# A change to a kernel

A Trainium2 kernel in Tile for eight cores. Each change is traced through the code before it is run; then its result is given, and at the end why.

## The inputs

From the reference program:

~~~python
kernel_name = 'mk_macaron_d1_jaxref_r8_f08bbd'
~~~

The reference program's inputs, by name, type and shape, before any split over the cores:

~~~text
L0_attn_x: bfloat16 [16, 256, 256]
L0_attn_Wq: bfloat16 [2048, 256]
L0_attn_Wk: bfloat16 [512, 256]
L0_attn_Wv: bfloat16 [512, 256]
L0_attn_Wo: bfloat16 [256, 2048]
L0_attn_qn_w: bfloat16 [128]
L0_attn_kn_w: bfloat16 [128]
L0_ffn_gate_w: bfloat16 [256, 768]
L0_ffn_up_w: bfloat16 [256, 768]
L0_ffn_down_w: bfloat16 [768, 256]
L0_ffn_gate_scale: bfloat16 [768]
L0_ffn_up_scale: bfloat16 [768]
L0_ffn_down_scale: bfloat16 [256]
~~~

## The kernel

This version passes the check below.

~~~python
import numpy as np
import ml_dtypes
import concourse.bass as bass
import concourse.tile as tile
from concourse import mybir
BF = mybir.dt.bfloat16
F32 = mybir.dt.float32
ALU = mybir.AluOpType
ACT = mybir.ActivationFunctionType
PSUM = bass.MemoryType.PSUM
D = 256
T = 256
HD = 128
NH = 16
NKV = 4
I = 768
NIT = I // 128
LN_EPS = 1e-5
RMS_EPS = 1e-6
def input_shard_spec():
    r = ("core_a", "core_b", "hbm")
    return {
        "L0_attn_x": (r, None, None),
        "L0_attn_Wq": (r, None),
        "L0_attn_Wk": (("core_a", "core_b"), "hbm"),
        "L0_attn_Wv": (("core_a", "core_b"), "hbm"),
        "L0_attn_Wo": (None, r),
        "L0_ffn_gate_w": (None, r),
        "L0_ffn_up_w": (None, r),
        "L0_ffn_down_w": (None, r),
        "L0_ffn_down_scale": (r,),
    }
def _tables():
    inv = 1.0 / 10000.0 ** (np.arange(0, HD, 2, dtype=np.float32) / HD)
    fr = np.arange(T, dtype=np.float32)[:, None] * inv[None, :]
    emb = np.concatenate([fr, fr], axis=-1)
    sgn = np.where(np.arange(HD) < 64, -1.0, 1.0).astype(np.float32)
    cs = np.stack([np.cos(emb).T, sgn[:, None] * np.sin(emb).T], axis=1)
    ident = np.eye(HD, dtype=np.float32)
    p = np.arange(128)[:, None]
    q = np.arange(64)[None, :]
    m = ((p >= q) & (p <= q + 64)).astype(np.float32)
    m0 = (p <= q).astype(np.float32)
    mask = np.stack([m0, m, m, m], axis=1)
    neg = np.ascontiguousarray((mask.transpose(2, 1, 0) - 1.0) * 1e30)
    b = ml_dtypes.bfloat16
    return (cs.astype(np.float32), ident.astype(b), mask.astype(b), neg.astype(b))
def kernel(tc, ins, outs):
    nc = tc.nc
    V, S, G, PE, SP = nc.vector, nc.scalar, nc.gpsimd, nc.tensor, nc.sync
    x, Wq, Wk, Wv, Wo = (ins["L0_attn_" + n] for n in ("x", "Wq", "Wk", "Wv", "Wo"))
    out = outs[0]
    csn, cmn, mkn, ngn = _tables()
    cs_d = nc.inline_tensor(csn, name="cs_tab")
    cm_d = nc.inline_tensor(cmn, name="cm_tab")
    mk_d = nc.inline_tensor(mkn, name="mk_tab")
    ng_d = nc.inline_tensor(ngn, name="ng_tab")
    from contextlib import ExitStack
    es = ExitStack()
    with es:
        cp = es.enter_context(tc.tile_pool(name="const", bufs=1))
        wp = es.enter_context(tc.tile_pool(name="wts", bufs=1))
        tp = es.enter_context(tc.tile_pool(name="tmp", bufs=2))
        pp = es.enter_context(tc.tile_pool(name="ps", bufs=5, space=PSUM))
        ET = mybir.EngineType
        es.enter_context(tc.manual_schedule(engines={ET.PE, ET.Activation, ET.DVE, ET.Pool, ET.SP}))
        def mm_bank(shape, dt=F32):
            return pp.tile(shape, dt, name="mm")
        xt = cp.tile([128, 4, D], BF, name="xt")
        xsrc = x.rearrange("b (t p) d -> b p t d", p=128)
        cm = cp.tile([128, 128], BF, name="cm")
        ident = cm[:]
        IC, DC = I // 8, D // 8
        fw = wp.tile([128, 2, 2, IC], BF, name="fw")
        dw = wp.tile([128, NIT, DC], BF, name="dw")
        wn = wp.tile([128, 6, 128], BF, name="wn")
        won = wp.tile([128, 2, D], BF, name="won")
        dsb = cp.tile([128, DC], BF, name="dsb")
        SP.dma_start(out=xt[:, 0:2], in_=xsrc[0])
        S.dma_start(out=fw[:, 0], in_=ins["L0_ffn_gate_w"].rearrange("(k p) i -> p k i", p=128))
        SP.dma_start(out=fw[:, 1], in_=ins["L0_ffn_up_w"].rearrange("(k p) i -> p k i", p=128))
        S.dma_start(out=cm[:], in_=cm_d[:])
        with nc.allow_non_contiguous_dma(reason="small"):
            SP.dma_start(out=dw[:], in_=ins["L0_ffn_down_w"].rearrange("(p t) d -> p t d", p=128))
        S.dma_start(out=wn[:, 0:4].rearrange("p (t k) d -> p t (k d)", t=2), in_=Wq.rearrange("(t p) d -> p t d", p=128))
        SP.dma_start(out=wn[:, 4], in_=Wk[:, :])
        S.dma_start(out=wn[:, 5], in_=Wv[:, :])
        SP.dma_start(out=xt[:, 2:4], in_=xsrc[1])
        S.dma_start(out=won[:], in_=Wo.rearrange("(t p) d -> p t d", p=128))
        SP.dma_start(out=dsb[:], in_=ins["L0_ffn_down_scale"][:].partition_broadcast(128))
        mhalf = cp.tile([128, 4], F32, name="mhalf")
        G.memset(mhalf[:], -0.5)
        warm = cp.tile([128, 4, 128], BF, name="warm")
        G.memset(warm[:], 0.0)
        sml = cp.tile([128, 15], BF, name="sml")
        cs = cp.tile([128, 2, T], F32, name="cs")
        mask = cp.tile([128, 4, 64], BF, name="mask")
        knw = ins["L0_attn_kn_w"].rearrange("(p o) -> p o", o=1)
        with nc.allow_non_contiguous_dma(reason="small"):
            G.dma_start(out=sml[:, 0:6], in_=ins["L0_ffn_gate_scale"].rearrange("(p t) -> p t", p=128))
            G.dma_start(out=sml[:, 6:12], in_=ins["L0_ffn_up_scale"].rearrange("(p t) -> p t", p=128))
            G.dma_start(out=sml[:, 12:13], in_=ins["L0_attn_qn_w"].rearrange("(p o) -> p o", o=1))
            G.dma_start(out=sml[:, 13:14], in_=knw)
            SP.dma_start(out=sml[0:64, 14:15], in_=knw[64:128])
            SP.dma_start(out=sml[64:128, 14:15], in_=knw[0:64])
        SP.dma_start(out=cs[:], in_=cs_d[:])
        SP.dma_start(out=mask[:], in_=mk_d[:])
        eps_rms = cp.tile([128, 1], F32, name="eps_rms")
        V.memset(eps_rms[:], RMS_EPS)
        ones = cp.tile([128, 32], BF, name="ones")
        V.memset(ones[:], 1.0)
        def copy(eng, dst, src):
            if eng is S:
                S.copy(dst, src)
            else:
                eng.tensor_copy(out=dst, in_=src)
        class LN:
            def __init__(self, src, tts, dstT, off):
                self.src, self.tts, self.dstT, self.off = src, tts, dstT, off
                n = len(tts)
                self.mv = tp.tile([128, n, 2], F32, name="mv", bufs=8)
                self.ve = tp.tile([128, n], F32, name="ve", bufs=8)
                self.rs = tp.tile([128, n], F32, name="rs", bufs=8)
            def stats(self, j):
                st = tp.tile([128, 6], F32, name="st", bufs=4)
                V.bn_stats(out=st[:], in_=self.src[:, self.tts[j]])
                V.bn_aggr(out=self.mv[:, j], in_=st[:])
            def rstd(self):
                V.tensor_scalar(out=self.ve[:], in0=self.mv[:, :, 1], scalar1=LN_EPS, scalar2=None, op0=ALU.add)
                G.tensor_tensor(out=self.rs[:], in0=self.ve[:], in1=mhalf[:, 0:len(self.tts)], op=ALU.pow)
            def norm(self, again=False):
                if not again:
                    self.xn = [tp.tile([128, D], BF, name="xn", bufs=6) for _ in self.tts]
                for tt, j, xn in zip(self.tts, range(2), self.xn):
                    V.tensor_scalar(out=xn[:], in0=self.src[:, tt], scalar1=self.mv[:, j, 0:1], scalar2=self.rs[:, j:j + 1], op0=ALU.subtract, op1=ALU.mult)
            def transpose(self, eng):
                self.transpose_mm()
                self.transpose_copy(eng)
            def transpose_mm(self):
                n = len(self.tts)
                self.ps = ps = mm_bank([128, 2, n, 128], BF)
                for j in range(n):
                    for k in range(2):
                        PE.transpose(ps[:, k, j], self.xn[j][:, k * 128:(k + 1) * 128], ident)
            def transpose_copy(self, eng):
                n = len(self.tts)
                copy(eng, self.dstT[:, :, self.off:self.off + 128 * n].rearrange("p k (j t) -> p k j t", j=n), self.ps[:])
        U16 = mybir.dt.uint16
        def quant(dst, src, n):
            e = tp.tile([128, n], BF, name="qe", bufs=2)
            V.tensor_scalar(out=e[:].bitcast(U16), in0=src.bitcast(U16), scalar1=0x7F80, scalar2=None, op0=ALU.bitwise_and)
            c = tp.tile([128, n], BF, name="qc", bufs=2)
            V.tensor_scalar(out=c[:], in0=e[:], scalar1=2.0 ** -6, scalar2=24.0, op0=ALU.max, op1=ALU.mult)
            t = tp.tile([128, n], BF, name="qt", bufs=2)
            V.tensor_tensor(out=t[:], in0=src, in1=c[:], op=ALU.add)
            if len(dst.shape) == 4:
                t, c = (a[:].rearrange("p (x c t) -> p x c t", x=4, t=NIT) for a in (t, c))
            else:
                t, c = t[:], c[:]
            V.tensor_tensor(out=dst, in0=t, in1=c, op=ALU.subtract)
        W_N = (4 * IC, NIT * DC, 6 * 128, 2 * D)
        wmine = [wp.tile([128, n], BF, name="wmine%d" % i) for i, n in enumerate(W_N)]
        wall = [wp.tile([128, 8, n], BF, name="wall%d" % i) for i, n in enumerate(W_N)]
        def gate_up_w(i, it, k):
            x = (2 * i + k) * NIT + it
            return wall[0][:].rearrange("p r n -> p (r n)")[:, x::4 * NIT]
        def down_w(it):
            return wall[1][:, :, it * DC:(it + 1) * DC]
        def wq_T(h, k):
            return wall[2][:, h // 2, h % 2 * 256 + k * 128:h % 2 * 256 + k * 128 + 128]
        def wk_T(h, k):
            return wall[2][:, 2 * h + k, 512:640]
        def wv_T(k):
            return wall[2][:, k::2, 640:768]
        def wo_T(h):
            return wall[3][:, h // 2, h % 2 * D:h % 2 * D + D]
        def gather_w(i):
            ccw.remote_dma_broadcast_einops(wall[i][:], wmine[i][:], remote_sem=ccw.sems[i], repeat="R p f -> S p R f")
            ccw.wait_inc(ccw.sems[i], 16, acquire=[wall[i][:]])
        def prepare_gate_up():
            quant(wmine[0][:].rearrange("p (c x t) -> p x c t", x=4, t=NIT), fw[:].rearrange("p i k c -> p (i k c)"), 4 * IC)
            gather_w(0)
        def prepare_down():
            n = NIT * DC
            q = tp.tile([128, n], BF, name="dq", bufs=1)
            quant(q[:], dw[:].rearrange("p t d -> p (t d)"), n)
            V.tensor_scalar(out=dsb[:], in0=dsb[:], scalar1=0.5, scalar2=None, op0=ALU.mult)
            V.tensor_tensor(out=wmine[1][:].rearrange("p (t d) -> p t d", d=DC), in0=q[:].rearrange("p (t d) -> p t d", d=DC),
                            in1=dsb[:].unsqueeze(1).to_broadcast([128, NIT, DC]), op=ALU.mult)
            gather_w(1)
        def prepare_qkv(eng):
            ps = mm_bank([128, 6, 128], BF)
            for t in range(6):
                PE.transpose(ps[:, t], wn[:, t], ident)
            copy(eng, wmine[2][:], ps[:].rearrange("p t o -> p (t o)"))
            gather_w(2)
        def prepare_o(eng):
            ps = mm_bank([128, 2, 2, 128], BF)
            for h in range(2):
                for t in range(2):
                    PE.transpose(ps[:, h, t], won[:, t, h * 128:(h + 1) * 128], ident)
            copy(eng, wmine[3][:], ps[:].rearrange("p h t o -> p (h t o)"))
            gather_w(3)
        class FFN:
            def __init__(self, srcT, res, dst):
                self.srcT, self.res, self.dst = srcT, res, dst
                self.fT = tp.tile([128, NIT, T], BF, name="fT")
                self.po = [None, None]
            def gate_up(self, it, j=None):
                n, lo = (T, 0) if j is None else (128, 128 * j)
                ps = mm_bank([128, 2, n])
                for i in range(2):
                    for k in range(2):
                        PE.matmul(ps[:, i], gate_up_w(i, it, k), self.srcT[:, k, lo:lo + n], start=k == 0, stop=k == 1)
                sg = tp.tile([128, n], BF, name="sg%d" % n, bufs=5)
                S.activation(out=sg[:], in_=ps[:, 0], func=ACT.Silu, scale=gs[:, it:it + 1])
                V.scalar_tensor_tensor(out=self.fT[:, it, lo:lo + n], in0=ps[:, 1], scalar=us[:, it:it + 1], in1=sg[:], op0=ALU.mult, op1=ALU.mult)
            def down(self, j):
                self.down_mm(j)
                self.down_add(j)
            def down_mm(self, j):
                self.po[j] = po = pp.tile([128, D], F32, name="o", bufs=3)
                for it in range(NIT):
                    PE.matmul(po[:].rearrange("p (a c) -> p a c", a=8), self.fT[:, it, j * 128:(j + 1) * 128], down_w(it), start=it == 0, stop=it == NIT - 1)
            def down_add(self, j):
                V.tensor_tensor(out=self.dst[j], in0=self.po[j][:], in1=self.res[:, j], op=ALU.add)
        xnT1 = cp.tile([128, 2, 512], BF, name="xnT1")
        l0 = LN(xt, (0, 1), xnT1, 0)
        l1 = LN(xt, (2, 3), xnT1, 256)
        S.preload_act_table_set("silu_and_others")
        smf = cp.tile([128, 12], F32, name="smf")
        gs = smf[:, 0:6]
        us = smf[:, 6:12]
        x1 = cp.tile([128, 4, D], F32, name="x1")
        x2 = cp.tile([128, 4, D], F32, name="x2")
        f0 = FFN(xnT1[:, :, 0:256], xt[:, 0:2], [x1[:, j] for j in (0, 1)])
        f1 = FFN(xnT1[:, :, 256:512], xt[:, 2:4], [x1[:, j] for j in (2, 3)])
        xTs, khs, vts, cTs = [], [], [], []
        KEY0 = (0, 0, 64, 128)
        VT = (0, 0, 1, 2)
        for b in range(2):
            khs.append(cp.tile([128, 2, 4, T], BF, name="kh%d" % b))
            xTs.append(cp.tile([128, 2, T], BF, name="xT%d" % b))
            vts.append(cp.tile([128, 3, 512], BF, name="vt%d" % b))
            cTs.append(cp.tile([128, NH, T], BF, name="cT%d" % b))
        w1 = cp.tile([128, 3], F32, name="w1")
        tabs = cp.tile([128, 2, 2, T], BF, name="tabs")
        l2 = [LN(x1, (2 * b, 2 * b + 1), xTs[b], 0) for b in range(2)]
        def rope_tables():
            V.tensor_scalar(out=w1[:, 0:1], in0=sml[:, 12:13], scalar1=1.0, scalar2=None, op0=ALU.add)
            V.tensor_scalar(out=w1[:, 1:3], in0=sml[:, 13:15], scalar1=1.0, scalar2=HD ** -0.5, op0=ALU.add, op1=ALU.mult)
            G.tensor_scalar(out=tabs[:, 1, 0], in0=cs[:, 0], scalar1=w1[:, 1:2], scalar2=None, op0=ALU.mult)
            G.tensor_scalar(out=tabs[:, 1, 1], in0=cs[:, 1], scalar1=w1[:, 2:3], scalar2=None, op0=ALU.mult)
            G.tensor_scalar(out=tabs[:, 0, 0], in0=cs[:, 0], scalar1=w1[:, 0:1], scalar2=None, op0=ALU.mult)
            G.tensor_scalar(out=tabs[:, 0, 1], in0=cs[:, 1], scalar1=w1[:, 0:1], scalar2=-1.0, op0=ALU.mult, op1=ALU.mult)
        dp = es.enter_context(tc.tile_pool(name="dram", bufs=12, space=bass.MemoryType.DRAM))
        def to_dram(r, n):
            d = dp.tile([4, n], BF, name="rd")
            SP.dma_start(out=d[:], in_=r[0:128:32])
            return d
        def from_dram(dst, d):
            SP.dma_start(out=dst, in_=d[:].rearrange("h t -> (h t)").partition_broadcast(128))
        FAST_B = (0, 1)
        FAST_E = (9,)
        sel = cp.tile([128, 4, 128], BF, name="sel")
        G.memset(sel[:], 0.0)
        for h in range(4):
            G.memset(sel[32 * h:32 * h + 32, h], 1.0 / 32)
        def pe_broadcast(r, n):
            out = []
            for h2 in range(2):
                ps = mm_bank([128, 2, n])
                for hh in range(2):
                    PE.matmul(ps[:, hh], sel[:, 2 * h2 + hh], r[:], start=True, stop=True)
                out.append(ps)
            return out
        esum = cp.tile([128, 8, 2], F32, name="esum")
        rsum = cp.tile([128, 8], F32, name="rsum")
        tiny = cp.tile([128, 1], F32, name="tiny")
        G.memset(tiny[:], 2.0 ** -62)
        flag = cp.tile([1, 1], mybir.dt.int32, name="flag")
        class Bundle:
            def __init__(self, b, g):
                self.b, self.g = b, g
                self.i = 5 * b + (0 if g is None else g + 1)
                self.w = wk_T if g is None else lambda h, k: wq_T(4 * g + h, k)
                self.fast_b = self.i in FAST_B
            def A(self, engs=(S, S)):
                xT = xTs[self.b]
                if self.g is None:
                    self.k2 = wp.tile([128, 2, 4, T], BF, name="k2%d" % self.b, tag="rx%d" % (2 + self.b))
                    qb = self.k2[:, 0]
                else:
                    qb = tp.tile([128, 4, T], BF, name="qb", bufs=6)[:]
                self.qb = qb
                for h2 in range(2):
                    ps = mm_bank([128, 2, T])
                    for hh in range(2):
                        for k in range(2):
                            PE.matmul(ps[:, hh], self.w(2 * h2 + hh, k), xT[:, k, 0:T], start=k == 0, stop=k == 1)
                    copy(engs[h2], qb[:, 2 * h2:2 * h2 + 2], ps[:])
            def square(self, engs=(V, V)):
                self.sq = sq = tp.tile([128, 4, T], BF, name="sq", bufs=4)
                for h2 in range(2):
                    h = slice(2 * h2, 2 * h2 + 2)
                    engs[h2].tensor_tensor(out=sq[:, h], in0=self.qb[:, h], in1=self.qb[:, h], op=ALU.mult)
            def B(self):
                ss = pp.tile([128, T], F32, name="o", bufs=3)
                for h in range(4):
                    PE.matmul(ss[32 * h:32 * h + 32], ones[:], self.sq[:, h], start=True, stop=True, tile_position=(0, 32 * h))
                ln = tp.tile([128, T], F32, name="ln", bufs=2)
                self.r = r = tp.tile([128, T], BF, name="r", bufs=8)
                S.activation(out=ln[:], in_=ss[:], func=ACT.Ln, scale=1.0 / HD, bias=eps_rms[:])
                S.activation(out=r[:], in_=ln[:], func=ACT.Exp, scale=-0.5)
                if not self.fast_b:
                    self.rd = to_dram(r, T)
            def H(self):
                if self.fast_b:
                    self.rb = pe_broadcast(self.r, T)
                else:
                    self.rb = tp.tile([128, 4, T], BF, name="rb", bufs=5)
                    from_dram(self.rb[:].rearrange("p h t -> p (h t)"), self.rd)
            def swap_raw(self):
                for a, b in ((0, 64), (64, 0)):
                    SP.dma_start(out=self.k2[a:a + 64, 1], in_=self.k2[b:b + 64, 0])
            def CK(self):
                m = tp.tile([128, 2, 4, T], BF, name="m", bufs=4)
                V.tensor_tensor(out=m[:], in0=self.k2[:], in1=tabs[:, 1].unsqueeze(2).to_broadcast([128, 2, 4, T]), op=ALU.mult)
                V.tensor_tensor(out=m[:, 0], in0=m[:, 0], in1=m[:, 1], op=ALU.add)
                for h2 in range(2) if self.fast_b else (slice(0, 4),):
                    h = slice(2 * h2, 2 * h2 + 2) if self.fast_b else h2
                    V.tensor_tensor(out=khs[self.b][:, 0, h], in0=m[:, 0, h], in1=self.rb[h2][:] if self.fast_b else self.rb[:], op=ALU.mult)
            def C(self):
                if self.g is None:
                    return self.CK()
                qb = self.qb
                if self.fast_b:
                    for h2 in range(2):
                        V.tensor_tensor(out=qb[:, 2 * h2:2 * h2 + 2], in0=qb[:, 2 * h2:2 * h2 + 2], in1=self.rb[h2][:], op=ALU.mult)
                else:
                    V.tensor_tensor(out=qb, in0=qb, in1=self.rb[:], op=ALU.mult)
                self.m = m = tp.tile([128, 2, 4, T], BF, name="m", bufs=4)
                V.tensor_tensor(out=m[:], in0=qb.unsqueeze(1).to_broadcast([128, 2, 4, T]),
                                in1=tabs[:, 0].unsqueeze(2).to_broadcast([128, 2, 4, T]), op=ALU.mult)
            def K(self):
                kh = khs[self.b]
                for a, b in ((0, 64), (64, 0)):
                    SP.dma_start(out=kh[a:a + 64, 1], in_=kh[b:b + 64, 0])
            def D(self):
                g, mq, kh = self.g, self.m, khs[self.b]
                self.pt = pt = tp.tile([128, 4, 4, 64], BF, name="pt", bufs=6)
                for j2 in range(2):
                    ps = mm_bank([128, 2, 4, 64])
                    for jj in range(2):
                        j = 2 * j2 + jj
                        for i in range(2):
                            PE.matmul(ps[:, jj], kh[:, i, g, KEY0[j]:KEY0[j] + 128], mq[:, i, :, 64 * j:64 * j + 64], start=i == 0, stop=i == 1)
                    S.activation(out=pt[:, 2 * j2:2 * j2 + 2], in_=ps[:], func=ACT.Exp,
                                 accum_out=esum[:, 4 * self.b + g, j2:j2 + 1])
            def M(self, engs):
                for j2 in range(2):
                    p = self.pt[:, 2 * j2:2 * j2 + 2]
                    engs[j2].tensor_tensor(out=p, in0=p, in1=mask[:, 2 * j2:2 * j2 + 2].unsqueeze(2).to_broadcast([128, 2, 4, 64]), op=ALU.mult)
            def E(self):
                pl = pp.tile([128, 256], F32, name="o", bufs=3)
                for j in range(4):
                    PE.matmul(pl[32 * j:32 * j + 32], ones[:], self.pt[:, j].rearrange("p h q -> p (h q)"), start=True, stop=True, tile_position=(0, 32 * j))
                ll = tp.tile([128, 256], F32, name="ln", bufs=2)
                S.activation(out=ll[:], in_=pl[:], func=ACT.Ln, bias=tiny[:])
                self.rl = rl = tp.tile([128, 256], BF, name="r", bufs=8)
                k = 4 * self.b + self.g
                S.activation(out=rl[:], in_=ll[:], func=ACT.Exp, scale=-1.0, accum_out=rsum[:, k:k + 1])
                if self.i not in FAST_E:
                    self.rld = to_dram(rl, 256)
            def G(self):
                self.rlb = rlb = tp.tile([128, 4, 256], BF, name="rlb", bufs=5)
                if self.i in FAST_E:
                    for j2, ps in enumerate(pe_broadcast(self.rl, 256)):
                        copy(S, rlb[:, 2 * j2:2 * j2 + 2], ps[:])
                else:
                    from_dram(rlb[:].rearrange("p h t -> p (h t)"), self.rld)
            def F(self, j2):
                g = self.g
                ps = mm_bank([128, 2, 4, 64])
                for jj in range(2):
                    j = 2 * j2 + jj
                    PE.matmul(ps[:, jj], vts[self.b][:, VT[j], g * 128:(g + 1) * 128], self.pt[:, j], start=True, stop=True)
                V.tensor_tensor(out=cTs[self.b][:, 4 * g:4 * g + 4, 128 * j2:128 * j2 + 128].rearrange("p h (j q) -> p j h q", j=2),
                                in0=ps[:], in1=self.rlb[:, 2 * j2:2 * j2 + 2].rearrange("p j (h q) -> p j h q", h=4), op=ALU.mult)
        def check_sums(dst):
            V.tensor_scalar(out=esum[:], in0=esum[:], scalar1=2.0 ** 60, scalar2=None, op0=ALU.is_le)
            V.tensor_tensor(out=esum[:, :, 0], in0=esum[:, :, 0], in1=esum[:, :, 1], op=ALU.mult)
            V.scalar_tensor_tensor(out=dst, in0=rsum[:], scalar=2.0 ** 38, in1=esum[:, :, 0], op0=ALU.is_le, op1=ALU.mult)
        def raise_flag(ok):
            ps = pp.tile([32, 8, 8], F32, name="o", bufs=3)
            PE.matmul(ps[:], ones[:], ok, start=True, stop=True)
            cnt = tp.tile([1, 1], F32, name="cnt", bufs=1)
            V.tensor_reduce(out=cnt[:], in_=ps[0:1].rearrange("p a b -> p (a b)"), axis=mybir.AxisListType.X, op=ALU.min)
            V.tensor_scalar(out=flag[:], in0=cnt[:], scalar1=127.5, scalar2=None, op0=ALU.is_lt)
        def robust_attention(b):
            neg = tp.tile([64, 4, 128], BF, name="neg", bufs=1)
            SP.dma_start(out=neg[:], in_=ng_d[:])
            for g in range(4):
                u = Bundle(b, g)
                u.fast_b = True
                for st in "A square B H C".split():
                    getattr(u, st)()
                pt = tp.tile([128, 4, 4, 64], BF, name="pt", bufs=6)
                for h in range(4):
                    ps = mm_bank([64, 4, 128])
                    for j in range(4):
                        for i in range(2):
                            PE.matmul(ps[:, j], u.m[:, i, h, 64 * j:64 * j + 64], khs[b][:, i, g, KEY0[j]:KEY0[j] + 128], start=i == 0, stop=i == 1)
                    sm = tp.tile([64, 4, 128], F32, name="sm", bufs=2)
                    V.tensor_tensor(out=sm[:], in0=ps[:], in1=neg[:], op=ALU.add)
                    mx = tp.tile([64, 4], F32, name="mx")
                    V.tensor_reduce(out=mx[:], in_=sm[:], axis=mybir.AxisListType.X, op=ALU.max)
                    V.tensor_tensor(out=sm[:], in0=sm[:], in1=mx[:].unsqueeze(2).to_broadcast([64, 4, 128]), op=ALU.subtract)
                    S.activation(out=sm[:], in_=sm[:], func=ACT.Exp)
                    sl = tp.tile([64, 4], F32, name="sl")
                    V.tensor_reduce(out=sl[:], in_=sm[:], axis=mybir.AxisListType.X, op=ALU.add)
                    V.reciprocal(out=sl[:], in_=sl[:])
                    pb = tp.tile([64, 4, 128], BF, name="pb", bufs=2)
                    V.tensor_tensor(out=pb[:], in0=sm[:], in1=sl[:].unsqueeze(2).to_broadcast([64, 4, 128]), op=ALU.mult)
                    pT = mm_bank([128, 4, 64], BF)
                    for j in range(4):
                        PE.transpose(pT[:, j], pb[:, j], cm[0:64, 0:64])
                    S.copy(pt[:, :, h], pT[:])
                for j2 in range(2):
                    ps = mm_bank([128, 2, 4, 64])
                    for jj in range(2):
                        j = 2 * j2 + jj
                        PE.matmul(ps[:, jj], vts[b][:, VT[j], g * 128:(g + 1) * 128], pt[:, j], start=True, stop=True)
                    S.copy(cTs[b][:, 4 * g:4 * g + 4, 128 * j2:128 * j2 + 128].rearrange("p h (j q) -> p j h q", j=2), ps[:])
            for j in range(2):
                wo(b, j)
        def values(b, engs):
            for j in range(2):
                ps = mm_bank([128, 512])
                for k in range(2):
                    PE.matmul(ps[:].rearrange("p (a c) -> p a c", a=4), xTs[b][:, k, 128 * j:128 * j + 128], wv_T(k), start=k == 0, stop=k == 1)
                copy(engs[j], vts[b][:, 2 * j], ps[:])
        def values_mid(b):
            vt = vts[b]
            SP.dma_start(out=vt[0:64, 1], in_=vt[64:128, 0])
            SP.dma_start(out=vt[64:128, 1], in_=vt[0:64, 2])
        wops = {}
        def wo_mm(b, j, g):
            tt = 2 * b + j
            if g == 0:
                wops[tt] = pp.tile([128, D], F32, name="o", bufs=3)
            for h in range(4 * g, 4 * g + 4):
                PE.matmul(wops[tt][:], cTs[b][:, h, j * 128:(j + 1) * 128], wo_T(h), start=h == 0, stop=h == NH - 1)
        def wo_add(b, j):
            tt = 2 * b + j
            V.tensor_tensor(out=x2[:, tt], in0=wops[tt][:], in1=x1[:, tt], op=ALU.add)
        def wo(b, j):
            for g in range(4):
                wo_mm(b, j, g)
            wo_add(b, j)
        us_ = [Bundle(b, g) for b in range(2) for g in (None, 0, 1, 2, 3)]
        xnT3 = [cp.tile([128, 2, T], BF, name="xnT3%d" % b) for b in range(2)]
        l3 = [LN(x2, (tt,), xnT3[tt // 2], tt % 2 * 128) for tt in range(4)]
        NOK = (0, 0, 8, 0)
        xo = [cp.tile([128, D + NOK[i]], BF, name="xo%d" % i) for i in range(4)]
        g0 = FFN(xnT3[0], x2[:, 0:2], [xo[j][:, 0:D] for j in (0, 1)])
        g1 = FFN(xnT3[1], x2[:, 2:4], [xo[j][:, 0:D] for j in (2, 3)])
        osrc = out.rearrange("(r b) (t p) d -> b t p r d", b=2, p=128)
        def gather(cc, i):
            cc.remote_dma_broadcast_einops(every[i][:], xo[i][:], remote_sem=cc.sems[i], repeat="R p f -> S p R f")
        def store(cc, i):
            cc.wait_inc(cc.sems[i], 16, acquire=[every[i][:]])
            SP.dma_start(out=osrc[i // 2, i % 2], in_=every[i][:, :, 0:D])
        collective = lambda tiles: tc.collective(replica_groups=[list(range(8))], shared_outs=[e[:] for e in tiles], sems=4)
        def token(k, n, o):
            if k == "a":
                ln = (l0, l1)[n]
                ln.stats(0)
                ln.stats(1)
                ln.rstd()
            elif k == "b":
                (l0, l1)[n].norm()
            elif k == "c":
                (l0, l1)[n].transpose(o[0])
            elif k == "Q":
                (prepare_gate_up, prepare_down)[n]()
            elif k == "k":
                V.tensor_copy(out=smf[:], in_=sml[:, 0:12])
            elif k == "h":
                rope_tables()
            elif k in "pr":
                (f0, f1)["pr".index(k)].gate_up(n)
            elif k == "X":
                f0.down(n)
                l2[0].stats(n)
                if n:
                    l2[0].rstd()
            elif k == "L":
                l2[0].norm()
            elif k == "Y":
                l2[0].transpose(o[0])
            elif k == "z":
                S.preload_act_table_set("natural_log_exp_and_others")
            elif k == "u":
                us_[n].swap_raw()
            elif k == "v":
                values_mid(n)
            elif k == "A":
                us_[n].A(o)
            elif k == "S":
                us_[n].square(o)
            elif k == "K":
                us_[5 * n].K()
            elif k == "V":
                values(n, o)
            elif k == "M":
                us_[n].M(o)
            elif k in "BHCDEG":
                getattr(us_[n], k)()
            elif k in "Ff":
                us_[n].F("Ff".index(k))
            elif k == "w":
                prepare_qkv(o[0])
            elif k == "o":
                prepare_o(o[0])
            elif k == "#":
                PE.matmul(mm_bank([128, 512])[:], warm[:, 0], warm[:].rearrange("p h c -> p (h c)"), start=True, stop=True)
            elif k == "x":
                f1.down_mm(n)
            elif k == "y":
                f1.down_add(n)
                l2[1].stats(n)
                if n:
                    l2[1].rstd()
            elif k == "l":
                l2[1].norm()
            elif k == "t":
                l2[1].transpose(o[0])
            elif k == "W":
                tt, g = n // 4, n % 4
                wo_mm(tt // 2, tt % 2, g)
                if g == 3:
                    wo_add(tt // 2, tt % 2)
                    l3[tt].stats(0)
                    l3[tt].rstd()
            elif k == "N":
                l3[n].norm()
            elif k == "T":
                l3[n].transpose(o[0])
            elif k == "Z":
                S.preload_act_table_set("silu_and_others")
            elif k == "q":
                g0.gate_up(n)
            elif k == "g":
                g1.gate_up(n % 6, n // 6)
        order = """
            # # # # # # # # # # a0 Q0 b0 Q1 w0:S o0:S c0:S a1 k b1 p0 p1 p2 p3 p4 p5 c1:S r0 r1 X0 X1 h L r2 r3
            Y:V r4 r5 z x0 x1 A0:SS y0 A1:SS y1 A2:SS S0:VV B0 l S2:VV A4:VS S1:GG u0 t:V B2 A3:SS H0 B1 H2 S4:GV
            S3:GG B4 C0 A5:SV A6:SS H1 S5:GV C1 K0 B3 H4 S6:GG u5 V0:SS B5 C2 C4 A7:SS S7:GG B6 D1 M1:GG H3 A8:SS
            H5 B7 v0 H6 S8:VG C5 D2 M2:GG C3 H7 D4 M4:VG A9:SV B8 K1 S9:GG E1 V1:SS H8 E2 C6 D3 G1 B9 C7 M3:GG E4
            C8 G2 H9 D6 E3 F1 D7 G4 f1 M7:VV G3 D8 M6:GG F2 f2 E6 v1 M8:GG C9 E7 W0 W1 F4 F3 G6 W4 f4 E8 f3 D9 W2
            M9:GV W3 f6 F6 G7 W5 E9 W6 W7 F7 f7 G9 Z N1 W12 G8 W8 N0 f8 f9 W9 F8 W13 F9 T0:S T1:S W14 W15 q1 q5
            W10 W11 q3 q4 q2 q0 N2 N3 d1 T2:V T3:S d0 g1 g9 g0 g3 g10 g4 g5 g2 g7 g11 g8 g6 d2 d3
        """
        toks = [(t[0], t[1:].split(":")) for t in order.split()]
        toks = [(k, int(a[0] or 0), [{"S": S, "V": V, "G": G}[e] for e in (a[1] if len(a) > 1 else "")]) for k, a in toks]
        first = [k for k, _, _ in toks].index("d")
        prepared = 1 + max(i for i, (k, _, _) in enumerate(toks) if k in "Qwo")
        with collective(wall) as ccw:
            for t in toks[:prepared]:
                token(*t)
        for t in toks[prepared:first]:
            token(*t)
        every = [wp.tile([128, 8, D + NOK[i]], BF, name="every%d" % i, tag="rx%d" % i) for i in range(4)]
        with collective(every) as cc:
            last = None
            for k, n, o in toks[first:]:
                if k != "d":
                    token(k, n, o)
                    continue
                if n == 2:
                    check_sums(xo[2][:, D:D + 8])
                (g0 if n < 2 else g1).down(n % 2)
                gather(cc, n)
                if last is not None:
                    store(cc, last)
                last = n
            raise_flag(every[2][:, :, D:D + 8])
            store(cc, last)
        bad = nc.values_load(flag[0:1, 0:1], min_val=0, max_val=1)
        with tc.If(bad > 0, preferred_fallthrough_block=False):
            S.preload_act_table_set("natural_log_exp_and_others")
            for b in range(2):
                robust_attention(b)
                for ln in l3[2 * b:2 * b + 2]:
                    ln.stats(0)
                    ln.rstd()
                    ln.norm(True)
            S.preload_act_table_set("silu_and_others")
            for b, g in enumerate((g0, g1)):
                for ln in l3[2 * b:2 * b + 2]:
                    ln.transpose(V)
                for it in range(6):
                    g.gate_up(it)
                g.down(0)
                g.down(1)
            with collective(every) as cc:
                for i in range(4):
                    gather(cc, i)
                for i in range(4):
                    store(cc, i)
~~~

## The check

Each version is built for the chip and then run in the instruction-level simulator with its race detector on. The run must end, and the outputs must be finite and agree with the reference within bounds. A version can fail by a data race, a semaphore race, a deadlock, NaN or inf, wrong values, a read of memory that it has not written, or a refusal by the build. The simulator fills memory that was never written with NaN and refuses most reads of bytes that still belong to an earlier tile. Tile gives a tile its slot at its first write; tiles of one tag take their slots in the order in which the code first writes them, while other ready work may be reordered; a deadlock over slots is found when the kernel is built. The race detector takes semaphore waits and drains, with what follows from them, as order. Queue order serves between TensorE's matmuls and transposes, except in the row-tile case below; on another engine it does not order a compute instruction's write after an earlier compute instruction's read, whatever the distance. It also counts as data races, when nothing orders them, two engines on one PSUM bank and 32-partition quadrant, reads included; two matmuls from different row tiles of one tiling mode into one bank and quadrant; and two Pool instructions in which different Q7 cores both read or both write the same 16 partitions, the cores being counted from each operand's start partition. A wait on an engine's compute instruction covers its earlier compute instructions. Most reads of SBUF or PSUM bytes last written under another tensor's name are refused, padding included.

## Change 1, to the kernel above

~~~diff
--- before.py
+++ after.py
@@ -260,8 +260,8 @@
             return d
         def from_dram(dst, d):
             SP.dma_start(out=dst, in_=d[:].rearrange("h t -> (h t)").partition_broadcast(128))
-        FAST_B = (0, 1)
-        FAST_E = (9,)
+        FAST_B = (8,)
+        FAST_E = (6,)
         sel = cp.tile([128, 4, 128], BF, name="sel")
         G.memset(sel[:], 0.0)
         for h in range(4):
@@ -554,13 +554,14 @@
             elif k == "g":
                 g1.gate_up(n % 6, n // 6)
         order = """
-            # # # # # # # # # # a0 Q0 b0 Q1 w0:S o0:S c0:S a1 k b1 p0 p1 p2 p3 p4 p5 c1:S r0 r1 X0 X1 h L r2 r3
-            Y:V r4 r5 z x0 x1 A0:SS y0 A1:SS y1 A2:SS S0:VV B0 l S2:VV A4:VS S1:GG u0 t:V B2 A3:SS H0 B1 H2 S4:GV
-            S3:GG B4 C0 A5:SV A6:SS H1 S5:GV C1 K0 B3 H4 S6:GG u5 V0:SS B5 C2 C4 A7:SS S7:GG B6 D1 M1:GG H3 A8:SS
-            H5 B7 v0 H6 S8:VG C5 D2 M2:GG C3 H7 D4 M4:VG A9:SV B8 K1 S9:GG E1 V1:SS H8 E2 C6 D3 G1 B9 C7 M3:GG E4
-            C8 G2 H9 D6 E3 F1 D7 G4 f1 M7:VV G3 D8 M6:GG F2 f2 E6 v1 M8:GG C9 E7 W0 W1 F4 F3 G6 W4 f4 E8 f3 D9 W2
-            M9:GV W3 f6 F6 G7 W5 E9 W6 W7 F7 f7 G9 Z N1 W12 G8 W8 N0 f8 f9 W9 F8 W13 F9 T0:S T1:S W14 W15 q1 q5
-            W10 W11 q3 q4 q2 q0 N2 N3 d1 T2:V T3:S d0 g1 g9 g0 g3 g10 g4 g5 g2 g7 g11 g8 g6 d2 d3
+            # a0 # Q0 # # a1 b0 b1 # Q1 w0:S o0:S k # # # c0:S c1:S # p5 p0 p4 p1 p2 p3 r3 r2 X0 X1 r1 r4 r0 r5 #
+            # x0 L z Y:S y0 x1 y1 A0:SS A2:SS A4:SS u0 h S0:VV S2:VV B0 l B2 S4:VV A1:VV t:V B4 S1:VG H0 A3:VS H2
+            S3:GV A5:SV B1 C0 H4 C2 A7:SS S5:GG H1 S7:GG C4 V0:SS K0 B3 # # B5 V1:SS C1 u5 A9:SS B7 # A6:SS H5 #
+            H3 S9:GG v0 S6:VG D2 A8:SS D4 # M2:VG C5 S8:GG H7 B9 M4:GG E2 K1 H9 # D1 # B8 B6 # G2 C3 C7 # D3
+            M1:VG H8 E4 H6 # M3:GG # E1 G4 # C8 D7 # C9 F2 E3 f2 D8 D9 C6 # M7:GG G1 G3 E7 M8:VG v1 G7 M9:GV f4
+            F1 F4 D6 M6:VG E8 E9 F3 f3 W0 W1 f1 G8 G9 E6 W2 W3 W4 G6 F7 f6 F6 N0 W5 f7 f8 W6 W7 T0:S W8 W12 f9
+            W13 F8 N1 W9 F9 W14 W15 T1:S W10 W11 Z q2 q1 q0 q5 q3 q4 N3 N2 # d1 T3:V T2:S d0 g1 g4 g7 g8 g10 g9
+            g5 g11 g2 g6 # g0 g3 d3 # d2 # # # # # # #
         """
         toks = [(t[0], t[1:].split(":")) for t in order.split()]
         toks = [(k, int(a[0] or 0), [{"S": S, "V": V, "G": G}[e] for e in (a[1] if len(a) > 1 else "")]) for k, a in toks]
~~~

### Trace

1. The hunks.
   - `FAST_B = (8,)` (was `(0, 1)`): bundle 8 gets its reciprocal by `pe_broadcast` into two `mm` banks. Bundles 0 and 1 now go through `to_dram`/`from_dram` (tags `rd`, `rb`).
   - `FAST_E = (6,)` (was `(9,)`): bundle 6's softmax reciprocal goes through PE, and bundle 9's goes through DRAM.
   - `order`: the whole token sequence is permuted. This touches the rotations of `mm`, `o`, `qb`, `sq`, `r`, `rb`, `m`, `pt`, `rlb`, `xn` and `fT`, and the order of `rd`. It also touches the activation table switches, and the tail, now `d1 ... d0 ... d3 # d2 # # # # # # #`, which drives `gather`, `store`, `cc.sems[0..3]` and `every[0..3]`.

2. Does `FAST_B` leave a path without a branch? `CK` for bundle 0 takes `(slice(0, 4),)` with `in1=self.rb[:]`, a bf16 SBUF tile of [128,4,256], the form bundle 5 already uses. `C` for bundle 8 multiplies `qb[:, 2*h2:2*h2+2]` by `self.rb[h2][:]`, one PSUM input and one SBUF input, which VectorE may take. Both shapes agree.

3. Does holding two `mm` banks from H8 to C8 starve the tag? Between them stand `E4 H6 # M3 # E1 G4 #`. E4 and E1 use tag `o`, and H6 and G4 are DMA. Three `#` matmuls take one bank each and have no reader. Two held plus one transient is below 5. D7's two banks come after C8 in code. No wait points forward.

4. DRAM tiles, `bufs=12`: nine B tokens plus seven E tokens make 16. The first writes run B0 B2 B4 B1 B3 B5 B7 B9 E2 B6 E4 E1 E3 E7 E8 E9. The 13th is E3.

5. Rotations in SBUF.
   - `qb` (6): A2 A4 A1 A3 A7 A9, then A6 after C2 and A8 after C4. Both C tokens precede.
   - `sq` (4): S3 after B0, S5 after B2, S7 after B4, S9 after B1, S6 after B3, S8 after B5. All are met.
   - `r` (8): entry 10 is B8, read by H8, and H8 precedes entry 18, E6.
   - `rb` (5): H0 H2 H4 H1 H5, then H3 after C0, H7 after C2, H9 after C4, H6 after C1. These are met.
   - `m` (4): C3 wants D2 past, C7 wants D4, C8 wants D1, C6 wants D3. All precede.
   - `pt` (6): D9 is the seventh and wants F2 and f2, which appear as `F2 E3 f2 D8 D9`. D6 wants F4 and f4, which appear as `f4 F1 F4 D6`.
   - `rlb` (5): G8 wants F2/f2, G9 wants F4/f4, G6 wants F1/f1, with `f1 G8 G9 E6` in the text. No slot waits on a later token.

6. Is each producer ahead of its reader? K0 follows C0 and precedes D2. `u5` follows A5 and precedes C5, and K1 follows C5 and precedes D7. v0 precedes f2 and v1 precedes f6. W0..W3 need F1, F2, F3, F4; W4..W7 need f1..f4; W8..W11 need F6..F9; W12..W15 need f6..f9. Reading `F7 f6 F6 N0 W5 f7 f8 W6 W7 T0:S W8 W12 f9 W13 F8 N1 W9 F9 W14 W15 T1:S W10 W11`, each is there. N0..N3 follow W3, W7, W11 and W15, which hold the statistics.

7. Tag `o` (3): at E6 only `wops[0]` is live, and W8 with W12 make two live. Neither reaches a fourth. Tag `fT` (2): `g0` starts at q2 after X0 and X1, and `g1` starts at g1 after x0 and x1.

8. Activation tables: every p and r (Silu) precedes `z`, every B, D and E (Ln, Exp) lies between `z` and `Z`, and q and g follow `Z`. The set is right throughout.

9. First collective: `prepared` is the index after `o0:S`. Q0, Q1, w0 and o0 are inside it, each `gather_w` with its own semaphore and its own wait. p5 comes after the waits.

10. The tail, run by hand. `first` is the index of d1.
    - d1: `g0.down(1)`, `gather(cc, 1)`, no store, `last = 1`.
    - d0: `gather(cc, 0)`, `store(cc, 1)`, `last = 0`.
    - d3: needs g6..g11, all earlier; `gather(cc, 3)`, `store(cc, 0)`, `last = 3`.
    - d2: `check_sums(xo[2][:, D:D + 8])`, `g1.down(0)`, `gather(cc, 2)`, `store(cc, 3)`, `last = 2`.
    - seven `#` tokens on PE, which touch neither `every` nor a semaphore.
    - then `raise_flag(every[2][:, :, D:D + 8])`, and only after it `store(cc, last)`, that is `store(cc, 2)`.

11. Which line orders the read in `raise_flag`? It does `PE.matmul(ps[:], ones[:], ok, ...)` with `ok` being columns 256..263 of all eight rows of `every[2]`. Seven of those rows come from the other cores. Their arrival is covered only by `cc.wait_inc(cc.sems[2], 16, acquire=[every[2][:]])`, which stands inside `store(cc, 2)`. In the earlier order d3 was last, so `store(cc, 2)` ran in the loop before `raise_flag`, and the trailing store was index 3. Now the wait for index 2 comes after the read. The engine lists are under `manual_schedule`, and nothing printed moves the wait up.

12. Does some other wait cover it? `store(cc, 3)` waits `sems[3]`, another buffer's semaphore, and index 3 was sent before index 2. The Trainium skill, on DMA, says that nothing orders transfers across the 16 engines, and that only the full semaphore count shows that data has landed. A dependence on this core's own `gather(cc, 2)` would cover at most what this core sent, not the peers' writes. The seven `#` matmuls give time, not order.

13. What is seen first? The peers' remote writes into `every[2]` and the PE read of the same SBUF bytes have no path between them, on any timing. If the read runs ahead of the arrivals, most of the bytes still belong to `k20`, which shares tag `rx2`, and the read would be refused. How the local broadcast is tracked as a write of `every[2]` is not printed, so that timing cannot be fixed. The missing order is certain either way.

14. Weighing: the rotations, producers and tables hold. The one fault is the swapped `d3 ... d2`, which puts the flag's read ahead of its acquire. The forecast is a data race on `every[2]`. A refused read of stale bytes is the next most likely form.

Verdict before the run: it fails with a data race (chance of passing: 4 in 100).

### Result

The version failed with a data race.

~~~text
concourse.bass_interp.WorkerRaceCondition: Worker process crashed during simulation: 1 (exit code 1), 3 (exit code 1), 4 (exit code 1), 5 (exit code 1), 6 (exit code 1), 7 (exit code 1), 8 (exit code 1)
Worker 1 raised bass_rust.RaceCondition: Multi-core race on every2_1322: prior op issued by core 0, current op issued by core 0 (detected on core 0)
READ(every2_1322) without proper synchronization with prior op WRITE(every2_1322) that updates collective_6_88 to 2, but this READ only waited on collective_6_88 >= 0.
Prior Instruction I-1476 :  PL RemoteDMABroadcastHostgenTriggerAnt wait:S[DVE_88]>=163 out=[dt.bfloat16@every2_1322_set:[[2112, 128], [1, 2112]]] in=[dt.bfloat16@xo2_211_set:[[264, 128], [1, 264]]] contiguous_bytes=528 remote_sem=107 remote_sem_name=collective_6_88 local_sem_update=SyncUpdate(sync_type='semaphore', id=130, ant_name='DMAHOSTGEN1_88', update_mode='sem-add-imm', update_value=16, update_reg=None) src_stride_d=0 src_stride_i=262144 src_stride_j=0 dst_stride_s=528 dst_stride_i=262144 dst_stride_j=0 dim_i=128 dim_j=1 dst_shared=False cce=0 cce_dtype=0 replica_group_size=8 port_peer_o [cut]
Current Instruction I-1494 :  PE Matmult wait:S[DMAHOSTGEN1_88]>=48 out=[dt.float32@o_1493_set:[[64, 32], [1, 64]]] in=[dt.bfloat16@every2_1322_set+256:[[2112, 128], [264, 8], [1, 8]], dt.bfloat16@ones_143_set:[[32, 128], [1, 32]]] start_tensor_calc=True stop_tensor_calc=True tile_size=(128, 32) tile_position=(0, 0) ldweights=False  update:S[PE_88]++1 layer=timed_kernel
Prior Instruction Traceback:
File "kernel.py", line 585, in kernel
gather(cc, n)
File "kernel.py", line 470, in gather
cc.remote_dma_broadcast_einops(every[i][:], xo[i][:], remote_sem=cc.sems[i], repeat="R p f -> S p R f")
~~~

## Trying a fix

Step 11 found it: `Matmult` I-1494 reads `every2_1322` with `collective_6_88 >= 0` against the increment to 2 by broadcast I-1476; its wait `DMAHOSTGEN1_88>=48` covers only local sends. The repair is to put `store(cc, last)` before `raise_flag`, valid for either last index.

~~~diff
--- before.py
+++ after.py
@@ -587,6 +587,6 @@
                     store(cc, last)
                 last = n
+            store(cc, last)
             raise_flag(every[2][:, :, D:D + 8])
-            store(cc, last)
         bad = nc.values_load(flag[0:1, 0:1], min_val=0, max_val=1)
         with tc.If(bad > 0, preferred_fallthrough_block=False):
~~~

`store(cc, 2)` now declares the count of 16 with `every[2]` acquired, so the later matmul of `raise_flag` waits for all eight senders. The output DMA and the matmul only read that buffer, and the flag is still written before `values_load`. No tile or slot is added. The remaining risk is a second fault in the permuted order that the race hid; the rotations of steps 3 to 7 speak against one. Chance of passing: 90 in 100.

The patched version passed the check.

The pass confirms that with `store(cc, last)` first, the matmul of `raise_flag` takes the wait on `sems[2]`. The patched version was not run on a chip. The patch cures the fault and keeps every line of the change. `wait_inc` executes nothing, and the last output DMA and the matmul both only read `every[2]`, so neither waits for the other. Putting `d2` back before `d3` should also serve (not run), but takes back part of the reorder.

## Why change 1 failed

The rule is settled: `cc.wait_inc` as used here only declares a count, and of this core's accesses of the acquired buffer only the later ones wait for it. Before the change `d3` came last, so its trip through the loop ran `store(cc, 2)` ahead of `raise_flag`.

A chip could be harmed too. All eight rows are read with no wait for the peers' data, and the Trainium skill says of a DMA that only the full count shows that its data landed. A stale flag could pick the wrong branch, or split the cores around the collective inside `tc.If` (not run).

The trace in hindsight. The forecast was right, by the right cause. Steps 10 and 11 decided it.

Step 1 calls the token sequence permuted. It also gains `#` tokens, and some engine letters change, such as `Y:V` to `Y:S`. Neither made the fault.

Step 9's "p5 comes after the waits" holds only in code order: `wait_inc` executes nothing, and the later readers of `wall[0]` do the waiting.

Recounted and correct: 16 DRAM tiles with E3 thirteenth, 18 entries of `r` with B8 tenth, and seven `#` after `d2`.

Step 13 spoke of the peers' writes. The printed pair is core 0's own send against core 0's read, so the local wait did not cover even that slice. The refused read of `k20` bytes was not what was reported first.

To carry over. When a reorder moves a `wait_inc`, check that every reader on this core of the gathered tile, not only its store, comes after the `wait_inc` that acquires that tile; a read that stands before the declaration in the code gets no wait from it.
